# A change to a kernel

A Trainium2 kernel in raw Bass. Each change is traced through the code before it is run; then its result is given, and at the end why.

## The inputs

From the reference program:

~~~python
kernel_name = 'mk_conv_attn_hybrid_d2_conv_nhwc256_r2_506969'
~~~

The reference program's inputs, by name, type and shape:

~~~text
x: float32 [8, 32, 25, 128]
L0_conv_W_in: float32 [512, 128]
L0_conv_conv_w: float32 [256, 4]
L0_conv_conv_b: float32 [256]
L0_conv_W_xproj: float32 [48, 256]
L0_conv_W_dt: float32 [256, 16]
L0_conv_b_dt: float32 [256]
L0_conv_A_log: float32 [256, 16]
L0_conv_D_skip: float32 [256]
L0_conv_W_out: float32 [128, 256]
L0_conv_ln_w: float32 [128]
L1_attn_W: float32 [128, 384]
L1_attn_proj_w: float32 [128, 128]
L1_attn_proj_b: float32 [128]
L1_ffn_Wr: float32 [128, 8]
L1_ffn_br: float32 [8]
L1_ffn_W1: float32 [8, 128, 256]
L1_ffn_b1: float32 [8, 256]
L1_ffn_W2: float32 [8, 256, 128]
L1_ffn_b2: float32 [8, 128]
L1_ffn_gamma: float32 [128]
L1_ffn_beta: float32 [128]
~~~

## The kernel

This version passes the check below. Parts that the changes do not touch are left out, as marked.

~~~python
import concourse.bass as bass
from concourse import mybir
from contextlib import ExitStack
class Signal:
    def __init__(self, sem, per_turn, primed=0):
        self.sem = sem
        self.per_turn = per_turn
        self.primed = primed
    def at(self, turn, k):
        return turn * self.per_turn + k + self.primed
class Order:
    def __init__(self, sem, per_turn):
        self.sem = sem
# ... lines 14 to 19 left out
def mamba_attention_moe(nc, x, w_in_t, conv_w, conv_b, w_xp_t, w_dt_t, b_dt, a_log, d_skip, w_out_t,
# ... lines 21 to 28 left out
    TOK = T * J
    P = 128
    GROUP = C // 32
    DI = w_out_t.shape[0]
    NC_ = DI // P
# ... lines 34 to 41 left out
    TT = 100
    NT = TOK // TT
# ... lines 44 to 54 left out
    DT0 = 96
# ... lines 56 to 62 left out
    with ctx:
# ... lines 64 to 74 left out
        conv_w_sb = sb("conv_w_sb", [P, NC_, TAPS])
        conv_b_sb = sb("conv_b_sb", [P, NC_])
        w_xp_sb = sb("w_xp_sb", [P, NC_, P])
        w_dt_sb = sb("w_dt_sb", [P, DI])
        b_dt_sb = sb("b_dt_sb", [P, NC_])
        a_sb = sb("a_sb", [P, NC_ * NG, NSG])
        fold = sb("fold", [P, DG])
        d_skip_sb = sb("d_skip_sb", [P, NC_])
        w_out_sb = sb("w_out_sb", [P, NC_, C])
# ... lines 84 to 95 left out
        neg_half = sb("neg_half", [P, NT])
        x_mean = sb("x_mean", [P, B])
        def by_chunk(name):
            return sb(name, [P, NC_, TOK])
        x_tok = sb("x_tok", [TT, NT, C])
# ... lines 101 to 107 left out
        conv_acc, z_act, xc, dt_sb, sp_e, sp_l = map(by_chunk, ("conv_acc", "z_act", "xc", "dt_sb", "sp_e", "sp_l"))
        xd = sb("xd", [P, TOK])
# ... lines 110 to 117 left out
        x_sum = sb("x_sum", [TT, NT, C])
        rms_v = sb("rms_v", [TT, 3, NT])
# ... lines 120 to 122 left out
        sq = over(hst, NT * C, rows=TT, k=NT, c=C)
        a_raw = over(u_rep, NC_ * NG * NS, k=NC_ * NG, s=NS)
        a_own = over(dt_rep, NC_ * NG * NS, q=NC_ * NG * NSG, s=SG)
        own_state = sb("own_state", [P, SG])
        o_rms = sq
        def norm_tiles(name):
            return {k: sb(f"{name}_{k}", [TT, a, NT]) if k != "stats" else sb(f"{name}_{k}", [TT, NT, a])
# ... lines 130 to 132 left out
        t1 = sb("t1", [TT, NT, C])
        lnT = sb("lnT", [P, TOK])
        NGB = 6
        def g(i):
            last_two = (conv_acc[:, 0, :], conv_acc[:, 1, :]) if i < NSTEP // 2 else (dt_sb[:, 1, :], sp_l[:, 1, :])
            return (dt_sb[:, 0, :], sp_l[:, 0, :], xd[:, :], lnT[:, :], *last_two)[i % NGB]
# ... lines 139 to 144 left out
        ln1_tok = over(probs, NT * C, rows=TT, k=NT, c=C)
        x_norm = probs[0:TT, :, :].rearrange("p a b -> p (a b)")[:, NT * C:2 * NT * C].rearrange("p (k c) -> p k c", k=NT)
# ... lines 147 to 157 left out
        o_rec = sb("o_rec", [TT, NT * H])
        o_tok = sb("o_tok", [TT, H, NT, HD])
        oT = part_rest
        o_tok_v = o_tok[:, :, :, :].rearrange("p h i d -> p h (i d)")
        t2 = sb("t2", [TT, NT, C])
        f_tok = o_tok[:, :, :, :].rearrange("p h i d -> p (h i d)").rearrange("p (k c) -> p k c", k=NT)
# ... lines 164 to 168 left out
        w1_e = pair(conv_acc, TOPK * F, k=TOPK, f=F)
        w2_e = pair(dt_sb, TOPK * F, k=TOPK, a=FC, c=C)
        w2_s = pair(xc, TOPK * F, k=TOPK, a=FC, c=C)
        lnf_tok = over(dt_rep, NT * C, rows=TT, k=NT, c=C)
        fT_e = [u_rep[:, z, :] for z in range(2)]
        hidden = [[t[:, i, :] for t in tiles for i in range(2)] for tiles in ((dA, hst), (z_act, sp_e))]
        f_e = pair(probs, NT * C, rows=TT, k=NT, c=C)
        t2_e = [over(t, NT * C, rows=TT, k=NT, c=C) for t in (b_rep, c_rep)]
# ... lines 177 to 190 left out
        def wide(b):
            return PS[:, b * BANK:b * BANK + TOK]
        dbu = wide(2)
# ... lines 194 to 200 left out
        dt_dram = nc.dram_tensor("dt_dram", (NC_, P, TOK), f32).ap()
        u_dram = nc.dram_tensor("u_dram", (NC_, P, TOK), f32).ap()
        b_dram = nc.dram_tensor("b_dram", (NS, TOK), f32).ap()
        c_dram = nc.dram_tensor("c_dram", (NS, TOK), f32).ap()
        t2_dram = nc.dram_tensor("t2_dram", (B, TT, NT * C), f32).ap()
        f_dram = nc.dram_tensor("f_dram", (B, TT, NT * C), f32).ap()
        fT_dram = nc.dram_tensor("fT_dram", (B, P, TOK), f32).ap()
        top_dram = nc.dram_tensor("top_dram", (B, TOPK), u32).ap()
        weights_in = sem("weights_in")
        weights_set = sem("weights_set")
        consts_pool = sem("consts_pool")
        consts_dve = sem("consts_dve")
        pads_set = sem("pads_set")
        a_exp = sem("a_exp")
        own_ready = sem("own_ready")
        a_ready = sem("a_ready")
        x_in = sig("x_in", 16)
        x_norm_in = sig("x_norm_in", 16)
        xT_up = sig("xT_up")
        chan_ready = sig("chan_ready")
        gmean_up = sig("gmean_up")
        gdev_ready = sig("gdev_ready")
        gvar_up = sig("gvar_up")
        gvar_ready = sig("gvar_ready")
        gstd_ready = sig("gstd_ready")
        xn_ready = sig("xn_ready")
        xz_up = sig("xz_up", 4)
        conv_done = sig("conv_done", 2)
        silu_done = sig("silu_done", 4)
        gn_tok_up = sig("gn_tok_up")
        xs_ready = freeing("xs_ready")
        xd_up = sig("xd_up")
        xd_ready = sig("xd_ready")
        bc_out = sig("bc_out", 32)
        dt_up = sig("dt_up", 2)
        dt_abs = sig("dt_abs", 2)
        dt_relu0 = sig("dt_relu0")
        dt_relu1 = sig("dt_relu1")
        sp_exp = sig("sp_exp", NC_)
        sp_ln = sig("sp_ln", NC_)
        dt_ready = sig("dt_ready", NC_)
# ... lines 242 to 248 stand in the diff
        UNIT_FROM, UNIT_TO = MAX_TO + 2, NSTEP - 2
        SUM_UP_AT = NSTEP // 2 + 2
        def step(i):
            rnd, gi = divmod(i, NG)
            ck, sg = divmod(rnd, NSG)
            return ck, sg, gi, rnd
        b_in = [sig(f"b_in{k}", 16 * NROUND // NBB) for k in range(NBB)]
        c_in = [sig(f"c_in{k}", 16 * NROUND // NBB) for k in range(NBB)]
        dt_in = [sig(f"dt_in{k}", 16 * NC_) for k in range(NG)]
        u_in = [sig(f"u_in{k}", 16 * NC_) for k in range(NG)]
        du_out = [sig(f"du_out{ck}", 32) for ck in range(NC_)]
        dbu_ready = sig("dbu_ready", NSTEP)
        dA_ready = sig("dA_ready", NSTEP)
        scan_done = sig("scan_done", NSTEP)
        g_ready = sig("g_ready", NSTEP)
        y_up = sig("y_up", NROUND)
        y_summed = sig("y_summed", NC_)
        y_ready = [sig(f"y_ready{k}") for k in range(NC_)]
        out_up = sig("out_up")
        rms_sq = sig("rms_sq")
        ms_ready = sig("ms_ready")
        rms_ready = sig("rms_ready")
        normed = sig("normed")
        ln1_var = sig("ln1_var")
        ln1_std = sig("ln1_std")
        ln1_ready = sig("ln1_ready")
        ln1T_up = sig("ln1T_up")
        ln1T_ready = sig("ln1T_ready")
        q_up = sig("q_up")
        k_up = sig("k_up")
        v_up = sig("v_up")
        qk_first = sig("qk_first", 2)
        qk_parts = sig("qk_parts", 2)
        v_copied = sig("v_copied")
# ... lines 283 to 381 left out
        def in_tj(ap):
            return ap.rearrange("p (t j) -> p j t", j=J)
        def by_jt(ap):
            return ap.rearrange("p (j t) -> p j t", j=J)
# ... lines 386 to 398 left out
        def _(sp):
# ... lines 400 to 409 left out
            for k in range(NC_ * NG):
                load(a_raw[:, k, :], a_log[k * DG:(k + 1) * DG, :].unsqueeze(1).to_broadcast([DG, SG, NS]))
            load(d_skip_sb[:, :], d_skip)
# ... lines 413 to 424 left out
            load(w_xp_sb[:, :, DT0:DT0 + RANK + NS], xp_v[:, :, 0:RANK + NS])
            load(w_dt_sb[DT0:DT0 + RANK, :], w_dt_t)
# ... lines 427 to 461 left out
            def front(n, m, f):
# ... lines 463 to 471 left out
                if f is not None:
                    sp.wait_ge(xd_ready.sem, xd_ready.at(f, 1))
                    sp.dma_start(b_dram, xd[DT0 + RANK:P, :]).then_inc(bc_out.sem, 16)
                    sp.dma_start(c_dram, xd[0:NS, :]).then_inc(bc_out.sem, 16)
# ... lines 476 to 563 left out
        def _(pool):
            nc.gpsimd.memset(w_xp_sb[:, :, :], 0.0)
            nc.gpsimd.memset(w_dt_sb[:, :], 0.0).then_inc(weights_set, 1)
# ... lines 567 to 614 left out
            def softplus_of_second_chunk(m):
                low, e, ln, dt = sp_e[:, 0, :], sp_e[:, 1, :], sp_l[:, 1, :], dt_sb[:, 1, :]
                pool.wait_ge(sp_exp.sem, sp_exp.at(m, NC_))
# ... lines 618 to 621 left out
                pool.wait_ge(sp_ln.sem, sp_ln.at(m, NC_))
                nc.gpsimd.tensor_tensor(dt, dt, ln, ALU.add).then_inc(dt_ready.sem, 1)
                pool.wait_ge(dt_ready.sem, dt_ready.at(m, NC_))
                nc.gpsimd.tensor_tensor(ln, dt, xc[:, 1, :], ALU.mult).then_inc(u_ready.sem, 1)
            def steps(n, m, f):
                for i in range(NSTEP):
                    if m is not None:
# ... lines 629 to 631 left out
                        if i == 2:
                            pool.wait_ge(dt_up.sem, dt_up.at(m, NC_))
                        if n is not None and i == 3:
                            pool.wait_ge(v_up.sem, v_up.at(n, 1))
                        if n is not None and i == 4:
                            pool.wait_ge(out_up.sem, out_up.at(n, 1))
# ... lines 638 to 648 left out
                        if i == SUM_UP_AT + 2:
                            pool.wait_ge(y_summed.sem, y_summed.at(m, 1))
                            nc.gpsimd.tensor_tensor(in_tj(conv_acc[:, 0, :]), by_jt(xc[:, 0, :]), by_jt(z_act[:, 0, :]),
                                                    ALU.mult).then_inc(y_ready[0].sem, 1)
            turns(lambda: None, norm, front, steps, lambda n: None)
            with nc.gpsimd.Fori(0, B // 2) as n:
                for z in range(2):
                    pool.wait_ge(lnf_var[z].sem, lnf_var[z].at(n, 1))
                    rsqrt(norm1["r"][:, 1, :], norm1["r"][:, 0, :]).then_inc(lnf_std[z].sem, 1)
                    fin = fin_e[z][:, :, :]
                    pool.wait_ge(lnf_ready[z].sem, lnf_ready[z].at(n, 1))
                    nc.gpsimd.tensor_tensor(fin, lnf_tok, beta_sb[:, :].unsqueeze(1).to_broadcast([TT, NT, C]),
                                            ALU.add).then_inc(lnf_read[z].sem, 1)
                    pool.wait_ge(lnf_read[z].sem, lnf_read[z].at(n, 1))
                    pool.wait_ge(e_t2_in[z].sem, e_t2_in[z].at(n, 16))
                    nc.gpsimd.tensor_tensor(fin, fin, t2_e[z], ALU.add).then_inc(fin_ready[z].sem, 1)
                    pool.wait_ge(fin_ready[z].sem, fin_ready[z].at(n, 1))
                    pool.dma_start(out_v[bass.ds(n * 2 + z, 1)].rearrange("o p k c -> (o p) k c"), fin).then_inc(out_stored[z].sem, 16)
                for z in range(2):
                    pool.wait_ge(out_stored[z].sem, out_stored[z].at(n, 16))
        @block.scalar
        def _(act):
            act.wait_ge(weights_in, NW[0])
            nc.scalar.activation(a_raw, a_raw, ACT.Exp).then_inc(a_exp, 1)
            def norm(f):
                pass
            def in_jt(ap):
                return ap.rearrange("p (j t) -> p t j", j=J)
            def by_tj(ap):
                return ap.rearrange("p (t j) -> p t j", j=J)
            def norm_apply(tiles, src, dst):
                for k in range(NT):
                    last = nc.scalar.activation(dst[:, k, :], src[:, k, :], ACT.Identity, scale=tiles["r"][:, 1, k:k + 1],
                                                bias=tiles["r"][:, 0, k:k + 1])
                return last
# ... lines 684 to 695 stand in the diff
                if n is not None:
                    act.wait_ge(oT_up.sem, oT_up.at(n, 1))
                    nc.scalar.copy(oT[:, :].rearrange("p (a t) -> p a t", a=2), halves(4)).then_inc(oT_ready.sem, 1)
                if f is not None:
                    silu_x(0)
                if n is not None:
                    act.wait_ge(proj_up.sem, proj_up.at(n, 1))
# ... lines 703 to 710 stand in the diff
                if m is not None:
                    act.wait_ge(out_up.sem, out_up.at(m, 1))
                    for k in range(NT):
# ... lines 714 to 724 stand in the diff
                    nc.scalar.copy(x_sum[:, :, :], tokens(6)).then_inc(xs_ready.sem, 1)
                if m is None and f is not None:
                    exp_of(f, 1)
                    ln_of(f, 1)
                    act.wait_ge(a_ready, 1)
# ... lines 730 to 736 stand in the diff
                nc.scalar.activation(sp_e[:, ck, :], sp_e[:, ck, :], ACT.Exp, scale=-1.0).then_inc(sp_exp.sem, 1)
            def ln_of(f, ck):
                act.wait_ge(sp_exp.sem, sp_exp.at(f, ck + 1))
                nc.scalar.activation(sp_l[:, ck, :], sp_e[:, ck, :], ACT.Ln, bias=1.0).then_inc(sp_ln.sem, 1)
            def apply_norm2(n):
                act.wait_ge(ln2_std.sem, ln2_std.at(n, 1))
                norm_apply(norm2, t2, f_tok).then_inc(ln2_ready.sem, 1)
            def copy_fT(n):
                act.wait_ge(fT_up.sem, fT_up.at(n, 1))
                nc.scalar.activation(fT.rearrange("p (a t) -> p a t", a=2), halves(4), ACT.Copy,
                                     accum_out=x_mean[:, n:n + 1]).then_inc(fT_ready.sem, 1)
            def last(n):
                apply_norm2(n)
                copy_fT(n)
            def decay(m, i):
                ck, sg, gi, rnd = step(i)
                if sg == 0:
                    act.wait_ge(dt_in[gi].sem, dt_in[gi].at(m, 16 * (ck + 1)))
                if i >= NDA:
                    act.wait_ge(scan_done.sem, scan_done.at(m, i - NDA + 1))
                nc.scalar.activation(dA[:, i % NDA, :].rearrange("p (j t) -> p j t", t=T)[:, :, 1:T],
                                     dt_rep[:, gi, :].rearrange("p (j t) -> p j t", t=T)[:, :, 1:T],
                                     ACT.Exp, scale=a_sb[:, ck * NG + gi, sg:sg + 1]).then_inc(dA_ready.sem, 1)
            def steps(n, m, f):
                for i in range(NSTEP):
                    if n is not None and i == 0:
                        act.wait_ge(ln1T_up.sem, ln1T_up.at(n, 1))
                        if m is not None:
                            act.wait_ge(u_ready.sem, u_ready.at(m, 1))
                        nc.scalar.copy(lnT[:, :].rearrange("p (a t) -> p a t", a=2), halves(6)).then_inc(ln1T_ready.sem, 1)
                    if m is not None and i == 0:
                        for k in range(1, NDA):
                            decay(m, k)
                    if m is not None and NDA <= i + 1 < NSTEP:
                        decay(m, i + 1)
                    if n is not None:
                        if i == LOW_AT:
                            act.wait_ge(q_up.sem, q_up.at(n, 1))
                            nc.scalar.copy(q_part[:, 0, :], wide(4)).then_inc(qk_first.sem, 1)
# ... lines 776 to 778 left out
                            nc.scalar.copy(k_part[:, 0, :], wide(6)).then_inc(qk_first.sem, 1)
                        if n > 0 and i == LOW_AT + 1:
# ... lines 781 to 785 left out
                        if i == LOW_AT + 2:
# ... lines 787 to 812 left out
            with nc.scalar.Fori(0, B // 2) as n:
                for z in range(2):
                    act.wait_ge(e_w1_in[z].sem, e_w1_in[z].at(n, e_w1_in[z].per_turn))
                    act.wait_ge(y_e_up[z].sem, y_e_up[z].at(n, 0))
                    for i in range(TOPK * FC):
                        k, fc = divmod(i, FC)
                        act.wait_ge(h_up[z].sem, h_up[z].at(n, i + 1))
                        nc.scalar.activation(hidden[z][i], wide(2 * (i % 2)), ACT.Gelu, bias=b1_e[z][:, k, fc:fc + 1]).then_inc(h_ready[z].sem, 1)
# ... lines 821 to 826 left out
        def _(dve):
# ... lines 828 to 837 left out
            def norm_stats(then, tiles, src, eps):
                stats, mv, r = tiles["stats"], tiles["mv"], tiles["r"]
                for k in range(NT):
# ... lines 841 to 849 left out
                return nc.vector.tensor_tensor(r[:, 0, :], mv[:, 2, :], mv[:, 1, :], ALU.add)
            def norm_apply(tiles, src, dst):
                for k in range(NT):
                    last = nc.vector.tensor_scalar(dst[:, k, :], src[:, k, :], tiles["mv"][:, 0, k:k + 1],
                                                   tiles["r"][:, 1, k:k + 1], ALU.add, ALU.mult)
                return last
            def gthen(f):
                return lambda ins: dve_order_g.after(dve, f, ins)
            def group_stats(f):
                dve.wait_ge(xT_up.sem, xT_up.at(f, 1))
                nc.vector.bn_stats(chan_stats[:, 0, :], bank(0, HALF))
                nc.vector.bn_stats(chan_stats[:, 1, :], bank(1, HALF)).then_inc(chan_ready.sem, 1)
            def group_mean(f):
                then = gthen(f)
                dve_order_g.count = 0
                dve.wait_ge(gmean_up.sem, gmean_up.at(f, 1))
                then(nc.vector.reduce_sum(grp[:, 1:2], gsum(0), X))
                then(nc.vector.tensor_scalar(grp[:, 0:1], grp[:, 1:2], 1.0 / NPART, None, ALU.mult))
                then(nc.vector.tensor_scalar(part_dev[:, :], part_mean, grp[:, 0:1], None, ALU.subtract))
                then(nc.vector.tensor_tensor(part_dev[:, :], part_dev[:, :], part_dev[:, :], ALU.mult))
                nc.vector.scalar_tensor_tensor(part_dev[:, :], part_m2, float(NPART) / TOK, part_dev[:, :],
                                               ALU.mult, ALU.add).then_inc(gdev_ready.sem, 1)
            def group_var(f):
                then = gthen(f)
                dve.wait_ge(gvar_up.sem, gvar_up.at(f, 1))
                then(nc.vector.reduce_sum(grp[:, 2:3], gsum(1), X))
                nc.vector.tensor_scalar(grp[:, 3:4], grp[:, 2:3], 1.0 / NPART, 1e-5, ALU.mult, ALU.add).then_inc(gvar_ready.sem, 1)
            def group_apply(f):
                dve.wait_ge(gstd_ready.sem, gstd_ready.at(f, 1))
                nc.vector.tensor_scalar(xnT[:, :].rearrange("p (a t) -> p a t", a=2), halves(0), grp[:, 0:1], grp[:, 4:5],
                                        ALU.subtract, ALU.mult).then_inc(xn_ready.sem, 1)
            def norm(f):
                group_stats(f)
                group_mean(f)
                group_var(f)
# ... lines 885 to 891 stand in the diff
                dve_order_t.count = 0
                dve_order_p.count = 0
                def fthen(ins):
                    dve_order_f.after(dve, f, ins)
                def tthen(ins):
                    dve_order_t.after(dve, m, ins)
                def pthen(ins):
                    dve_order_p.after(dve, n, ins)
                def convolve(ck):
                    dve.wait_ge(xz_up.sem, xz_up.at(f, ck + 1))
                    src = wide((2, 6)[ck])
                    fthen(nc.vector.tensor_scalar(sp_e[:, ck, :], src, conv_w_sb[:, ck, TAPS - 1:TAPS],
                                                  conv_b_sb[:, ck:ck + 1], ALU.mult, ALU.add))
                    for back in range(1, TAPS):
                        ins = nc.vector.scalar_tensor_tensor(
                            sp_e[:, ck, back * J:], src[:, 0:TOK - back * J],
                            conv_w_sb[:, ck, TAPS - 1 - back:TAPS - back], sp_e[:, ck, back * J:], ALU.mult, ALU.add)
                        if back < TAPS - 1:
                            fthen(ins)
                    ins.then_inc(conv_done.sem, 1)
                def sthen(ins):
                    dve_order_s.after(dve, f, ins)
                def low_part(ck, then):
                    dve.wait_ge(sp_exp.sem, sp_exp.at(f, ck + 1))
                    then(nc.vector.tensor_scalar(lnT[:, :], sp_e[:, ck, :], 1.0, 1.0, ALU.add, ALU.subtract))
                    then(nc.vector.tensor_tensor(lnT[:, :], sp_e[:, ck, :], lnT[:, :], ALU.subtract))
                    relu = (dt_relu0, dt_relu1)[ck]
                    dve.wait_ge(relu.sem, relu.at(f, 1))
                    then(nc.vector.tensor_tensor(dt_sb[:, ck, :], dt_sb[:, ck, :], lnT[:, :], ALU.add))
                def dt_and_u(ck):
                    dve.wait_ge(sp_ln.sem, sp_ln.at(f, ck + 1))
                    nc.vector.tensor_tensor(dt_sb[:, ck, :], dt_sb[:, ck, :], sp_l[:, ck, :], ALU.add).then_inc(dt_ready.sem, 1)
                    dve.wait_ge(dt_ready.sem, dt_ready.at(f, ck + 1))
                    nc.vector.tensor_tensor(sp_l[:, ck, :], dt_sb[:, ck, :], xc[:, ck, :], ALU.mult).then_inc(u_ready.sem, 1)
                if n is not None:
                    dve.wait_ge(oTok_up.sem, oTok_up.at(n, 1))
                    for b in range(4):
                        src = PS[0:TT, (4 + b) * BANK:(5 + b) * BANK].rearrange("p (k d) -> p k d", d=32)
                        last = nc.vector.reciprocal(o_rec[:, 16 * b:16 * (b + 1)], src[:, :, HD])
                    pthen(last)
                    for b in range(4):
                        src = PS[0:TT, (4 + b) * BANK:(5 + b) * BANK].rearrange("p (k d) -> p k d", d=32)
                        rec = o_rec[:, 16 * b:16 * (b + 1)].unsqueeze(2).to_broadcast([TT, 16, HD])
                        last = nc.vector.tensor_tensor(o_tok[:, :, 2 * b:2 * b + 2, :].rearrange("p h i d -> p i h d"),
                                                       src[:, :, 0:HD].rearrange("p (i h) d -> p i h d", h=H),
                                                       rec.rearrange("p (i h) d -> p i h d", h=H), ALU.mult)
# ... lines 938 to 949 stand in the diff
                    nc.vector.tensor_tensor(t2[:, :, :], t1[:, :, :], tokens(6), ALU.add).then_inc(t2_ready.sem, 1)
                    dve.wait_ge(t2_ready.sem, t2_ready.at(n, 1))
                    norm_stats(pthen, norm2, t2, 1e-5).then_inc(ln2_var.sem, 1)
                if f is not None:
                    dve.wait_ge(dt_abs.sem, dt_abs.at(f, 1))
                    nc.vector.tensor_scalar(dt_sb[:, 0, :], wide(2), b_dt_sb[:, 0:1], 0.0, ALU.add, ALU.max).then_inc(dt_relu0.sem, 1)
                    low_part(0, fthen)
                    dt_and_u(0)
                if m is not None:
                    dve.wait_ge(rms_sq.sem, rms_sq.at(m, 1))
                    nc.vector.tensor_scalar(rms_v[:, 1, :], rms_v[:, 0, :], 1.0 / C, 1e-6, ALU.mult, ALU.add).then_inc(ms_ready.sem, 1)
                if m is not None:
                    dve.wait_ge(rms_ready.sem, rms_ready.at(m, 1))
                    for k in range(NT):
                        last = nc.vector.scalar_tensor_tensor(o_rms[:, k, :], tokens(4)[:, k, :], rms_v[:, 2, k:k + 1], ln_w_sb[:, :],
                                                              ALU.mult, ALU.mult)
                    last.then_inc(normed.sem, 1)
                    dve.wait_ge(normed.sem, normed.at(m, 1))
                    dve.wait_ge(t2_ready.sem, t2_ready.at(m, 0))
                    dve.wait_ge(xs_ready.sem, xs_ready.at(m, 1))
                    tthen(nc.vector.tensor_tensor(t1[:, :, :], x_sum[:, :, :], o_rms, ALU.add))
                    norm_stats(tthen, norm1, t1, 1e-5).then_inc(ln1_var.sem, 1)
                if m is None and f is not None:
                    low_part(1, sthen)
                    dt_and_u(1)
                if m is None and f is not None:
                    dve.wait_ge(own_ready, 1)
                    dve.wait_ge(a_exp, 1)
                    nc.vector.tensor_tensor(a_own, a_raw.rearrange("p k (g s) -> p (k g) s", s=SG),
                                            own_state[:, :].unsqueeze(1).to_broadcast([P, NC_ * NG * NSG, SG]), ALU.mult).then_inc(own_ready, 1)
                    dve.wait_ge(own_ready, 2)
                    nc.vector.tensor_reduce(a_sb[:, :, :].rearrange("p k g -> p (k g)"), a_own, axis=X, op=ALU.add).then_inc(own_ready, 1)
                    dve.wait_ge(own_ready, 3)
                    nc.vector.tensor_scalar(a_sb[:, :, :], a_sb[:, :, :], -1.0, None, ALU.mult).then_inc(a_ready, 1)
                if f is not None and sample(f + 1) is not None:
                    group_stats(f + 1)
                    group_mean(f + 1)
                assert n is None or dve_order_p.count == dve_order_p.per_turn, dve_order_p.count
                assert m is None or dve_order_t.count == dve_order_t.per_turn, dve_order_t.count
                assert f is None or dve_order_f.count == dve_order_f.per_turn, dve_order_f.count
            def steps(n, m, f):
                dve_order_a.count = 0
                def athen(ins):
                    dve_order_a.after(dve, n, ins)
                def low_parts(i):
                    part, b = ((q_part, 4), (k_part, 6))[i]
                    dve.wait_ge(qk_first.sem, qk_first.at(n, i + 1))
                    athen(nc.vector.tensor_tensor(part_rest[:, :], wide(b), part[:, 0, :], ALU.subtract))
                    athen(nc.vector.tensor_copy(part[:, 1, :], part_rest[:, :]))
                    nc.vector.tensor_tensor(part[:, 2, :], part_rest[:, :], part[:, 1, :], ALU.subtract).then_inc(qk_parts.sem, 1)
                    dve.wait_ge(qk_parts.sem, qk_parts.at(n, i + 1))
                def negate_keys(half):
                    dve.wait_ge(stacks_in[half].sem, stacks_in[half].at(n, 16 * NSTK))
                    nc.vector.tensor_scalar(k_neg[:, 4 * half:4 * half + 4, :], k_stack[0:KST, 4 * half:4 * half + 4, 0:HALF],
                                            -1.0, None, ALU.mult).then_inc(k_neg_ready.sem, 1)
                for i in range(NSTEP):
                    if n is not None and i == MAX_FROM:
                        negate_keys(0)
                    if m is not None:
                        ck, sg, gi, rnd = step(i)
                        k = rnd % NBB
                        if sg == 0:
# ... lines 1012 to 1019 stand in the diff
                        dve.wait_ge(dA_ready.sem, dA_ready.at(m, i + 1))
                        if i >= 2:
                            dve.wait_ge(g_ready.sem, g_ready.at(m, i - 1))
                        dve.wait_ge(dbu_ready.sem, dbu_ready.at(m, i + 1))
                        nc.vector.tensor_tensor_scan(hst[:, i % 2, :], dA[:, i % NDA, :], dbu, 0.0,
                                                     ALU.mult, ALU.add).then_inc(scan_done.sem, 1)
                        if i == SUM_UP_AT:
                            dve.wait_ge(y_up.sem, y_up.at(m, NSG))
                            sum_up(0).then_inc(y_summed.sem, 1)
                    if f is not None and i == 0:
                        group_var(f)
                    if f is not None and i == 1:
                        group_apply(f)
                    if n is not None:
                        if i == LOW_AT:
                            low_parts(0)
                            low_parts(1)
                        for j in max_share(i):
                            _, _, found = max_item(j)
                            if j == PER_ACC - 2:
                                negate_keys(1)
                            dve.wait_ge(relu_ready.sem, relu_ready.at(n, j + 1))
                            dve.wait_ge(smax_up.sem, smax_up.at(n, j + 1))
                            dve.sem_inc(tile_seen.sem, 1)
                            nc.vector.tensor_tensor_reduce(probs[:, j % NPROB, :], bank(4 + 2 * (j % 2), HALF),
                                                           probs[:, j % NPROB, :], 1.0, LOWEST, ALU.add, ALU.max,
                                                           found).then_inc(smax_read.sem, 1)
                        if i == MAX_TO - 1:
                            dve.wait_ge(smax_read.sem, smax_read.at(n, NMAX))
                            athen(nc.vector.tensor_tensor(q_max[:, NST - 1, :].rearrange("p (a i) -> p a i", i=4),
                                                          q_max_last[:, :].unsqueeze(2).to_broadcast([P, 2, 4]),
                                                          strip_of[:, :].unsqueeze(1).to_broadcast([P, 2, 4]), ALU.mult))
                            athen(nc.vector.tensor_scalar(q_max_rest[:, :, :], q_max[:, :, :], -1.0, None, ALU.mult))
                            athen(nc.vector.tensor_copy(q_max_parts[:, :, 0, :], q_max_rest[:, :, :]))
# ... lines 1054 to 1104 left out
            def residual(bt):
# ... lines 1106 to 1111 left out
                ethen(nc.vector.tensor_tensor(f_e[z], f_e[z], b2_s[z][:, :].unsqueeze(1).to_broadcast([TT, NT, C]), ALU.add))
            residual(0)
            for bt in range(B):
# ... lines 1115 to 1124 left out
                nc.vector.tensor_tensor(lnf_tok, lnf_tok, gamma_sb[:, :].unsqueeze(1).to_broadcast([TT, NT, C]),
# ... lines 1126 to 1128 left out
        def _(pe):
            pe.wait_ge(consts_pool, 1)
            def channel_major(src, b):
                for k in range(NT):
# ... lines 1133 to 1135 left out
            def over_spans(b, lhsT, rhs, start=True, stop=True):
                for at, width in SPANS:
                    last = nc.tensor.matmul(PS[:, b * BANK + at:b * BANK + at + width], lhsT, rhs[:, at:at + width],
                                            start=start, stop=stop)
                return last
            def sum_states(m, rnd):
                ck, sg = divmod(rnd, NSG)
                pe.wait_ge(g_ready.sem, g_ready.at(m, (rnd + 1) * NG))
                if sg == 0 and ck > 0:
                    pe.wait_ge(y_summed.sem, y_summed.at(m, ck))
# ... lines 1146 to 1163 left out
            def norm(f):
                group_transpose(f)
                group_mean(f)
                group_var(f)
                pe.wait_ge(weights_in, NW[0])
            def project_in(b, e):
                return over_spans(b, w_in_sb[:, e * P:(e + 1) * P], xnT)
            def front(n, m, f):
                def out_project(tiles):
                    for k in tiles:
                        for ck in range(NC_):
                            last = nc.tensor.matmul(PS[0:TT, 4 * BANK + k * C:4 * BANK + (k + 1) * C], conv_acc[:, ck, k * TT:(k + 1) * TT],
                                                    w_out_sb[:, ck, :], start=(ck == 0), stop=(ck == NC_ - 1))
                    return last
                def x_project(ck):
                    for at, width in SPANS:
                        last = nc.tensor.matmul(PS[:, 2 * BANK + at:2 * BANK + at + width], w_xp_sb[:, ck, :],
                                                xc[:, ck, at:at + width], start=(ck == 0), stop=(ck == NC_ - 1))
                    return last
                if f is not None:
                    pe.wait_ge(xn_ready.sem, xn_ready.at(f, 1))
                    if m is not None:
                        pe.wait_ge(scan_done.sem, scan_done.at(m, NSTEP))
                    project_in(2, 0).then_inc(xz_up.sem, 1)
                if m is not None:
                    sum_states(m, NROUND - 1)
                if n is not None:
                    pe.wait_ge(o_tok_ready.sem, o_tok_ready.at(n, 1))
                if f is not None:
                    if m is not None:
                        pe.wait_ge(xs_ready.sem, xs_ready.at(m, 1))
                    project_in(6, 1).then_inc(xz_up.sem, 1)
                if n is not None:
                    channel_major(o_tok_v, 4).then_inc(oT_up.sem, 1)
# ... lines 1198 to 1203 stand in the diff
                if n is not None:
                    pe.wait_ge(att_ready.sem, att_ready.at(n, 1))
                    for k in range(NT):
                        last = nc.tensor.transpose(PS[0:TT, 6 * BANK + k * C:6 * BANK + (k + 1) * C], oT[:, k * TT:(k + 1) * TT], ident[:, :])
                    last.then_inc(attT_up.sem, 1)
# ... lines 1209 to 1227 stand in the diff
                    for k in range(NT):
                        o = PS[0:TT, 6 * BANK + k * C:6 * BANK + (k + 1) * C]
# ... lines 1230 to 1238 stand in the diff
                    group_transpose(f + 1)
                    group_mean(f + 1)
                    group_var(f + 1)
            def feature_major(n):
                pe.wait_ge(ln2_ready.sem, ln2_ready.at(n, 1))
                channel_major(f_tok, 4).then_inc(fT_up.sem, 1)
            def steps(n, m, f):
                def max_scores(j):
                    def queries(j):
                        kt, strips, _ = max_item(j)
                        for at, rows, h in strips:
                            yield slice(at, at + rows), h, q_stack[0:KST, h, kt * P:kt * P + rows]
                    if j == 0:
                        pe.wait_ge(v_copied.sem, v_copied.at(n, 1))
                        pe.wait_ge(qk_parts.sem, qk_parts.at(n, 2))
                        if n > 0:
                            pe.wait_ge(fT_ready.sem, fT_ready.at(n - 1, 1))
                    for k in ([0, 1] if j == 0 else [j + 1] if j + 1 < NMAX else []):
                        if k % PER_ACC == 0:
                            pe.wait_ge(k_neg_ready.sem, k_neg_ready.at(n, k // PER_ACC + 1))
                        if k >= 2:
                            pe.wait_ge(relu_ready.sem, relu_ready.at(n, k - 1))
                        for strip, h, q in queries(k):
                            nc.tensor.matmul(bank(5 + 2 * (k % 2), HALF)[strip], q, k_stack[0:KST, h, HALF:TOK], start=True, stop=False)
                            last = nc.tensor.matmul(bank(5 + 2 * (k % 2), HALF)[strip], q, k_neg[:, h, :], start=False, stop=True)
                        last.then_inc(diff_up.sem, 1)
                    if j >= 2:
                        pe.wait_ge(smax_read.sem, smax_read.at(n, j - 1))
                    for strip, h, q in queries(j):
                        last = nc.tensor.matmul(bank(4 + 2 * (j % 2), HALF)[strip], q, k_stack[0:KST, h, 0:HALF], start=True, stop=True)
                    last.then_inc(smax_up.sem, 1)
                def four_times_v(group):
                    acc, first = divmod(group, NST - 1)
                    pe.wait_ge(probs_ready.sem, probs_ready.at(n, units_of(group)[-1] + 1))
                    if acc and first == 0:
# ... lines 1274 to 1294 left out
                if n is not None:
# ... lines 1296 to 1300 left out
                    over_spans(4, w_qkv_sb[:, 0:C], lnT).then_inc(q_up.sem, 1)
                    over_spans(6, w_qkv_sb[:, C:2 * C], lnT).then_inc(k_up.sem, 1)
                    pe.wait_ge(qk_parts.sem, qk_parts.at(n, 1))
                    for k, (at, rows) in enumerate(ST):
                        for strip in range(0, P, rows):
                            last = nc.tensor.matmul(PS[strip:strip + rows, 4 * BANK + k * C:4 * BANK + (k + 1) * C], lnT[:, at:at + rows],
# ... lines 1307 to 1315 left out
                for i in range(NSTEP):
                    if n is not None:
# ... lines 1318 to 1331 left out
                        if i == UNIT_TO + 1:
                            pe.wait_ge(o_copied.sem, o_copied.at(n, 4))
                            for k in range(NT):
                                for gr in range(2):
                                    o = 4 * BANK + k * 2 * P + gr * P
                                    last = nc.tensor.transpose(PS[0:TT, o:o + P], o_raw[:, gr, k:TOK:NT], ident[:, :])
# ... lines 1338 to 1354 left out
            def first_layer(bt):
                n, z = divmod(bt, 2)
                pe.wait_ge(e_w1_in[z].sem, e_w1_in[z].at(n, e_w1_in[z].per_turn))
                for i in range(TOPK * FC):
# ... lines 1359 to 1364 left out
                    over_spans(2 * (i % 2), w1_e[z][:, k, fc * P:(fc + 1) * P], fT_e[z]).then_inc(h_up[z].sem, 1)
            def second_layer(bt):
# ... lines 1367 to 1370 left out
                for kt in range(NT):
# ... lines 1372 to 1408 left out
~~~

## The check

Each version is built for the chip and then run in the instruction-level simulator with its race detector on. The run must end, and the outputs must be finite and agree with the reference within bounds. A version can fail by a data race, a semaphore race, a deadlock, NaN or inf, wrong values, a read of memory that it has not written, or a refusal by the build. The simulator fills memory that was never written with NaN and refuses most reads of bytes that still belong to an earlier tile.

## Change 1, to the kernel above

~~~diff
--- before.py
+++ after.py
@@ -242,7 +242,7 @@
         u_ready = sig("u_ready", NC_)
         NSTEP = NC_ * NSG * NG
         NROUND = NC_ * NSG
-        LOW_AT = 1
+        LOW_AT = 2
         LN_AT = LOW_AT + 3
         FT_AT = LOW_AT + 4
         MAX_FROM, MAX_TO = 7, 9
@@ -684,12 +684,14 @@
             def front(n, m, f):
                 def silu_x(ck):
                     if m is not None:
-                        act.wait_ge(y_ready[ck].sem, y_ready[ck].at(m, 1))
+                        if ck == 0:
+                            act.wait_ge(y_ready[0].sem, y_ready[0].at(m, 1))
+                        act.wait_ge(y_summed.sem, y_summed.at(m, NC_))
                     act.wait_ge(conv_done.sem, conv_done.at(f, ck + 1))
                     nc.scalar.activation(in_jt(xc[:, ck, :]), by_tj(sp_e[:, ck, :]), ACT.Silu).then_inc(silu_done.sem, 1)
                 def silu_z(ck):
                     act.wait_ge(xz_up.sem, xz_up.at(f, NC_ + ck + 1))
-                    nc.scalar.activation(in_jt(z_act[:, ck, :]), by_tj(wide(2 * ck)), ACT.Silu).then_inc(silu_done.sem, 1)
+                    nc.scalar.activation(in_jt(z_act[:, ck, :]), by_tj(wide(0)), ACT.Silu).then_inc(silu_done.sem, 1)
                 def absolute(ck):
                     act.wait_ge(dt_up.sem, dt_up.at(f, ck + 1))
                     nc.scalar.activation(sp_e[:, ck, :], wide(2 * (1 - ck)), ACT.Abs, bias=b_dt_sb[:, ck:ck + 1]).then_inc(dt_abs.sem, 1)
@@ -703,8 +705,10 @@
                     nc.scalar.activation(oT[:, :], wide(4), ACT.Relu, bias=proj_b_sb[:, 0:1]).then_inc(att_ready.sem, 1)
                 if f is not None:
                     silu_x(1)
+                    silu_z(0)
                     act.wait_ge(xd_up.sem, xd_up.at(f, 1))
                     nc.scalar.copy(xd[:, :], wide(2)).then_inc(xd_ready.sem, 1)
+                    silu_z(1)
                     absolute(0)
                     exp_of(f, 0)
                     ln_of(f, 0)
@@ -714,11 +718,11 @@
                         last = nc.scalar.activation(sq[:, k, :], tokens(4)[:, k, :], ACT.Square, accum_out=rms_v[:, 0, k:k + 1])
                     last.then_inc(rms_sq.sem, 1)
                 if f is not None:
-                    silu_z(0)
-                    silu_z(1)
                     absolute(1)
                     act.wait_ge(dt_abs.sem, dt_abs.at(f, 2))
                     nc.scalar.activation(dt_sb[:, 1, :], wide(0), ACT.Relu, bias=b_dt_sb[:, 1:2]).then_inc(dt_relu1.sem, 1)
+                    if m is not None:
+                        decay(f, 0)
                     act.wait_ge(gn_tok_up.sem, gn_tok_up.at(f, 1))
                     if m is not None:
                         act.wait_ge(ln1_var.sem, ln1_var.at(m, 1))
@@ -730,7 +734,7 @@
                 if m is not None:
                     act.wait_ge(ln1_std.sem, ln1_std.at(m, 1))
                     norm_apply(norm1, t1, ln1_tok).then_inc(ln1_ready.sem, 1)
-                if f is not None:
+                if m is None and f is not None:
                     decay(f, 0)
             def exp_of(f, ck):
                 act.wait_ge(dt_abs.sem, dt_abs.at(f, ck + 1))
@@ -885,7 +889,7 @@
                 group_apply(f)
                 dve.wait_ge(weights_in, NW[0])
             def sum_up(ck):
-                return nc.vector.scalar_tensor_tensor(xc[:, ck, :], xc[:, ck, :], d_skip_sb[:, ck:ck + 1], wide(0),
+                return nc.vector.scalar_tensor_tensor((xc[:, 0, :], lnT[:, :])[ck], xc[:, ck, :], d_skip_sb[:, ck:ck + 1], wide(0),
                                                       ALU.mult, ALU.add)
             def front(n, m, f):
                 dve_order_f.count = 0
@@ -938,12 +942,14 @@
                     last.then_inc(o_tok_ready.sem, 1)
                 if f is not None:
                     convolve(0)
-                    convolve(1)
                 if m is not None:
                     dve.wait_ge(y_up.sem, y_up.at(m, NROUND))
                     sum_up(1).then_inc(y_summed.sem, 1)
+                if f is not None:
+                    convolve(1)
+                if m is not None:
                     dve.wait_ge(y_summed.sem, y_summed.at(m, NC_))
-                    nc.vector.tensor_tensor(in_tj(conv_acc[:, 1, :]), by_jt(xc[:, 1, :]), by_jt(z_act[:, 1, :]),
+                    nc.vector.tensor_tensor(in_tj(conv_acc[:, 1, :]), by_jt(lnT[:, :]), by_jt(z_act[:, 1, :]),
                                             ALU.mult).then_inc(y_ready[1].sem, 1)
                 if n is not None:
                     dve.wait_ge(attT_up.sem, attT_up.at(n, 1))
@@ -1012,8 +1018,6 @@
                             dve.wait_ge(u_in[gi].sem, u_in[gi].at(m, 16 * (ck + 1)))
                         if gi == 0:
                             dve.wait_ge(b_in[k].sem, b_in[k].at(m, 16 * (rnd // NBB + 1)))
-                        if i == 0:
-                            dve.wait_ge(silu_done.sem, silu_done.at(m, 2 * NC_))
                         if i >= 1:
                             dve.wait_ge(scan_done.sem, scan_done.at(m, i))
                         nc.vector.tensor_tensor(dbu, u_rep[:, gi, :], b_rep[:, k, :], ALU.mult).then_inc(dbu_ready.sem, 1)
@@ -1198,6 +1202,9 @@
                     pe.wait_ge(oT_ready.sem, oT_ready.at(n, 1))
                     over_spans(4, proj_w_sb[:, :], oT).then_inc(proj_up.sem, 1)
                 if f is not None:
+                    if m is not None:
+                        pe.wait_ge(y_summed.sem, y_summed.at(m, NC_))
+                    project_in(0, 2).then_inc(xz_up.sem, 1)
                     pe.wait_ge(silu_done.sem, silu_done.at(f, 1))
                     x_project(0)
                     pe.wait_ge(conv_done.sem, conv_done.at(f, 2))
@@ -1209,19 +1216,15 @@
                 if f is not None:
                     pe.wait_ge(silu_done.sem, silu_done.at(f, 2))
                     x_project(1).then_inc(xd_up.sem, 1)
+                    pe.wait_ge(silu_done.sem, silu_done.at(f, NC_ + 1))
+                    project_in(0, 3).then_inc(xz_up.sem, 1)
+                    pe.wait_ge(xd_ready.sem, xd_ready.at(f, 1))
+                    over_spans(2, w_dt_sb[DT0:P, 0:P], xd[DT0:P, :]).then_inc(dt_up.sem, 1)
                 if m is not None:
                     for ck in range(NC_):
                         pe.wait_ge(y_ready[ck].sem, y_ready[ck].at(m, 1))
-                    out_project(range(NT // 2))
+                    out_project(range(NT)).then_inc(out_up.sem, 1)
                 if f is not None:
-                    pe.wait_ge(xd_ready.sem, xd_ready.at(f, 1))
-                    over_spans(2, w_dt_sb[DT0:P, 0:P], xd[DT0:P, :]).then_inc(dt_up.sem, 1)
-                if m is not None:
-                    out_project(range(NT // 2, NT)).then_inc(out_up.sem, 1)
-                if f is not None:
-                    if m is not None:
-                        pe.wait_ge(y_summed.sem, y_summed.at(m, NC_))
-                    project_in(0, 2).then_inc(xz_up.sem, 1)
                     if n is not None:
                         pe.wait_ge(t2_ready.sem, t2_ready.at(n, 1))
                     pe.wait_ge(x_in.sem, x_in.at(f, 16))
@@ -1230,9 +1233,7 @@
                         nc.tensor.matmul(o, xnT[:, k * TT:(k + 1) * TT], ident[:, :], start=True, stop=False)
                         last = nc.tensor.matmul(o, ident[0:TT, 0:TT], x_tok[:, k, :], start=False, stop=True)
                     last.then_inc(gn_tok_up.sem, 1)
-                    pe.wait_ge(dt_relu0.sem, dt_relu0.at(f, 1))
-                    project_in(2, 3).then_inc(xz_up.sem, 1)
-                    pe.wait_ge(silu_done.sem, silu_done.at(f, NC_ + 1))
+                    pe.wait_ge(silu_done.sem, silu_done.at(f, 2 * NC_))
                     over_spans(0, w_dt_sb[DT0:P, P:2 * P], xd[DT0:P, :]).then_inc(dt_up.sem, 1)
                 if f is not None and sample(f + 1) is not None:
                     pe.wait_ge(dt_relu1.sem, dt_relu1.at(f, 1))
~~~

### Trace

1. Hunks in order.
- `LOW_AT` goes from 1 to 2, so `LN_AT` is 5 and `FT_AT` is 6.
- ScalarE front: `silu_x` waits `y_ready[0]` only for chunk 0, plus `y_summed` at `NC_`. `silu_z` always reads `wide(0)`.
- ScalarE front: `silu_z(0)` follows `silu_x(1)`, and `silu_z(1)` follows the `xd` copy. `decay(f, 0)` moves ahead of `gn_tok_up` when m exists.
- VectorE: `sum_up(1)` writes `lnT`. `convolve(1)` moves behind `sum_up(1)`. The chunk 1 gate multiply reads `lnT` and `z_act[:, 1, :]`.
- VectorE steps: the `silu_done` wait at `i == 0` goes.
- TensorE: `project_in(0, 2)` and `project_in(0, 3)` move early and both use bank 0. `out_project` becomes one block. The last dt matmul waits for `silu_done` at 4.

2. `LOW_AT = 2`. Does the pipeline still turn? VectorE reaches step 2 after `g_ready` of step 0. ScalarE at step 2 first issues `decay(m, 3)`, then the q and k copies, which need `q_up` and `k_up` from TensorE. `v_up` needs `qk_parts` at 1, produced by VectorE at step 2. GpSimd waits for `v_up` at step 3 before g(3), which is `lnT`. VectorE at step 2 asks only for `g_ready` of the first product, so no printed wait forms a loop. `FT_AT` 6 is below `MAX_FROM` 7, before the first `max_scores` wait for `fT_ready`. Some consumers are in left-out lines.

3. `sum_up(1)` into `lnT`. Are the old bytes free? `lnT` is g(3), g(9) and so on, read by TensorE in `sum_states`. The line `dve.wait_ge(y_up.sem, y_up.at(m, NROUND))` covers the last of these reads. The result is read after `dve.wait_ge(y_summed.sem, y_summed.at(m, NC_))`, so the read-after-write is closed. The next writer of `lnT` is `low_part(0, fthen)` on VectorE itself; when n exists, VectorE's `t2_ready` wait stands between the multiply and that write. The instruction has one PSUM input and one SBUF tensor, which is legal.

4. `silu_x(1)` overwrites `xc[:, 1, :]`. Its old reader is now only `sum_up(1)`, since the multiply reads `lnT`. The new `y_summed` wait at 2 covers it. For chunk 0, the GpSimd multiply reads `xc[:, 0, :]` and `z_act[:, 0, :]`, and `y_ready[0]` is waited for before `silu_x(0)`. `silu_z(0)` comes later on the same queue, so `z_act[:, 0, :]` is also free.

5. `silu_z(1)` overwrites `z_act[:, 1, :]` for turn f. Who last read it? The VectorE multiply for turn m:
`nc.vector.tensor_tensor(in_tj(conv_acc[:, 1, :]), by_jt(lnT[:, :]), by_jt(z_act[:, 1, :]), ALU.mult).then_inc(y_ready[1].sem, 1)`.
Before the change, ScalarE waited for `y_ready[ck]` with ck = 1 inside `silu_x(1)`, ahead of both `silu_z` calls. That wait is gone, so another chain would have to order the multiply before the write.

6. Candidates on ScalarE up to `silu_z(1)`, with m and f present: `y_ready[0]`, `y_summed` at 2, `conv_done` at 1 and 2, `oT_up`, `proj_up`, `xz_up` at 3, `xd_up`, `xz_up` at 4. On VectorE the order is `convolve(0)`, `sum_up(1)` (`y_summed` = 2), `convolve(1)` (`conv_done` = 2), then the multiply (`y_ready[1]`). Both `y_summed` and `conv_done` are incremented by instructions ahead of the multiply, so neither reports its completion.

7. The chain through TensorE for `xz_up` at 4. Before `project_in(0, 3)`, TensorE waits for `xn_ready`, `scan_done`, the waits of `sum_states`, `o_tok_ready`, `xs_ready` of m, `oT_ready`, `y_summed` at 2, `silu_done` at 1, `conv_done` at 2, `att_ready`, `silu_done` at 2 and `silu_done` at 3. The `silu_done` values come from `silu_x(0)`, `silu_x(1)` and `silu_z(0)`. `att_ready` and `oT_ready` come from ScalarE, and `o_tok_ready` from VectorE before `convolve(0)`. `xs_ready` at (m, 1) comes from ScalarE in the preceding turn. The only `y_ready[1]` wait stands after `project_in(0, 3)`, just before `out_project(range(NT))`. The line counts around these hunks leave no hidden line in this part of either queue.

8. Could in-order issue save it? The multiply and the activation are on different engines. The Trainium skill's architecture overview states that engines run in parallel and synchronize only through semaphores, and that unsynchronized concurrent access is a real hazard. In time the multiply probably starts right after `convolve(1)`, while ScalarE still performs `silu_x(1)` and `silu_z(0)`. That is duration, not order. Nothing makes `silu_z(1)` wait, so the read of `z_act[:, 1, :]` and its overwrite are unordered in every turn that has both m and f.

9. PSUM bank 0. `project_in(0, 2)` waits for `y_summed` at 2, so `sum_up(1)` has read it. `project_in(0, 3)` waits for `silu_done` at 3, so `silu_z(0)` has read it. The final dt matmul waits for `silu_done` at 4. With m absent, `xn_ready` covers `group_apply` reading `halves(0)`. These close.

10. Bank 2. The `xd` copy is followed by `xd_ready` before the dt matmul. Its readers are `absolute(0)` and the VectorE relu. The first `dbu` write follows on VectorE after `low_part(0)` waits for `sp_exp` at 1, which follows `dt_abs`. The removed `silu_done` wait guarded the old `wide(2)` read by `silu_z(1)`, which no longer exists.

11. `decay(f, 0)` earlier. The slot `dA[:, 0, :]` was last read by scans of m, all before `y_summed` at 2. It waits for `dt_in[0]`, fed after `dt_ready` of chunk 0. VectorE's path to that passes `dt_abs`, `sp_exp` and `sp_ln` of chunk 0, all issued earlier by ScalarE. The DMA queue's own waits are left out, so a hang cannot be settled there, but the printed part shows no cycle.

12. Weighing. Bank reuse and the `xc` overwrite are ordered. The `z_act[:, 1, :]` write after read has lost its only semaphore, and no transitive path replaces it. Values would likely still be right by timing, so the race detector is the expected first failure, as a data race between VectorE's read and ScalarE's write.

Verdict before the run: it fails with a data race (chance of passing: 10 in 100).

### Result

The version failed with a data race.

~~~text
RaceCondition: Single-core race (core 0)
WRITE(z_act) without proper synchronization with prior op READ(z_act) which is DVE instruction #123, but this WRITE is only synchronized with DVE instructions through #122.
Prior Instruction I-7258 : DVE TensorTensor wait:S[y_summed]>=2 out=[dt.float32@conv_acc_set+800:[[1600, 128], [1, 25], [25, 32]]] in=[dt.float32@lnT_set:[[800, 128], [1, 800]], dt.float32@z_act_set+800:[[1600, 128], [1, 800]]] op=AluOpType.mult  update:S[y_ready1]++1
Current Instruction I-2879 : ACT Activation wait:S[xz_up]>=8 out=[dt.float32@z_act_set+800:[[1600, 128], [1, 32], [32, 25]]] in=[dt.float32@PS_set:[[4096, 128], [1, 800]], 0, 1, 0] func=ActivationFunctionType.Silu  update:S[silu_done]++1
~~~

## Trying a fix

Steps 5 to 8 found this: DVE #123 is the chunk 1 multiply (`y_summed` >= 2, turn 0), and the write is `silu_z(1)` at `xz_up` >= 8, turn 1. DVE #122 excludes the multiply. ScalarE needs the lost `y_ready[1]` wait, placed before `silu_z(1)`.

~~~diff
--- before.py
+++ after.py
@@ -691,4 +691,6 @@
                     nc.scalar.activation(in_jt(xc[:, ck, :]), by_tj(sp_e[:, ck, :]), ACT.Silu).then_inc(silu_done.sem, 1)
                 def silu_z(ck):
+                    if m is not None and ck == 1:
+                        act.wait_ge(y_ready[1].sem, y_ready[1].at(m, 1))
                     act.wait_ge(xz_up.sem, xz_up.at(f, NC_ + ck + 1))
                     nc.scalar.activation(in_jt(z_act[:, ck, :]), by_tj(wide(0)), ACT.Silu).then_inc(silu_done.sem, 1)
~~~

The wait counts the multiply's own increment, so its read of `z_act[:, 1, :]` precedes the overwrite; chunk 0 already has `y_ready[0]`. VectorE reaches the multiply after `convolve(1)` and needs nothing from `silu_z(1)`, so no printed loop appears. The next increment of `y_ready[1]` follows on the same engine. The remaining risk is a fault hidden behind this one, in the unprinted consumers of `LOW_AT` or the queue feeding the early `decay(f, 0)`. Chance of passing: 80 in 100.

The patched version passed the check.

The pass confirms that this one wait orders the overwrite and that neither doubt named in the forecast, `LOW_AT` or the early `decay(f, 0)`, hid a fault in this check; the patched version was not run on a chip. The patch cures the fault and keeps every line of change 1. It gives up the overlap of `silu_z(1)`, and of the ScalarE work queued behind it, with the multiply.

## Why change 1 failed

A write on one engine must be ordered, by its own wait or through a chain of waits, behind every read of the old bytes on another engine. Before change 1 that order stood several times over. It stood in `silu_x(1)`, and on TensorE, whose `y_ready` loop preceded `project_in(0, 2)` and `project_in(2, 3)`. It also stood in ScalarE's wait for `out_up`, ahead of both `silu_z` calls. For `silu_z(1)` it stood in TensorE's wait for `dt_relu0` ahead of `project_in(2, 3)` too, since VectorE issues that relu behind the multiply. The change took away all of these.

On a chip the hazard is real, since the Trainium skill's overview says engines run in parallel and synchronize only through semaphores. Whether the bytes would actually be overwritten early is not run.

The trace in hindsight. The verdict was right, by the right cause. Steps 5 to 7 decided it, and the message confirms them.

Step 12 is false in "has lost its only semaphore": the old TensorE order also led from the multiply to both `silu_z` calls, through its `y_ready` loop ahead of the last two input projections.

Step 2 is false in "asks only for `g_ready` of the first product". At step 2 VectorE also waits for `dA_ready` at 3, `dbu_ready` at 3 and `scan_done` at 2, and `low_parts` waits for `qk_first`. Step 2's "first issues `decay(m, 3)`" is a guess, because the value of `NDA` is left out.

Step 4 is false in "only `sum_up(1)`": `x_project(1)` and the product that forms `u` for chunk 1 also read `xc[:, 1, :]`. Their results feed the scans of m, so both have ended before `y_summed` reaches 2, and the step's conclusion holds.

Steps 2 and 11 left hang doubts resting on left-out lines. The patched version keeps `LOW_AT = 2` and the earlier `decay(f, 0)`, so its pass settles both for the simulator.

To carry over. When a wait is removed because one buffer's reader has moved, or a write is moved ahead of a wait, list every other buffer whose reader that same wait covered, here `z_act[:, 1, :]` as well as `xc[:, 1, :]`. Then check that each later overwrite is still ordered behind that reader, by its own wait, by a chain of waits or by an explicit drain.
